# A change to a kernel

A Trainium2 kernel in raw Bass. Each change is traced through the code before it is run; then its result is given, and at the end why.

## The inputs

The reference program's inputs, by name, type and shape:

~~~text
x: float32 [2, 2048, 512]
ctx_768: float32 [2, 128, 384]
g_xattn: float32 [2]
g_ffn: float32 [2]
L0_xattn_Wq: float32 [512, 512]
L0_xattn_bq: float32 [512]
L0_xattn_Wkv: float32 [1024, 384]
L0_xattn_bkv: float32 [1024]
L0_xattn_Wo: float32 [512, 512]
L0_xattn_bo: float32 [512]
L0_ffn_w_router: float32 [512]
L0_ffn_W_qkv: float32 [1536, 512]
L0_ffn_W_out: float32 [512, 512]
L0_ffn_g1: float32 [512]
L0_ffn_g2: float32 [512]
L0_ffn_W1: float32 [1365, 512]
L0_ffn_W2: float32 [1365, 512]
L0_ffn_W3: float32 [512, 1365]
L1_xattn_Wq: float32 [512, 1024]
L1_xattn_Wk: float32 [384, 1024]
L1_xattn_Wv: float32 [384, 1024]
L1_xattn_Wo: float32 [1024, 512]
L1_xattn_bo: float32 [512]
L1_ffn_w1: float32 [2048, 512]
L1_ffn_conv_w: float32 [2048, 1, 3]
L1_ffn_conv_b: float32 [2048]
L1_ffn_w2: float32 [512, 2048]
~~~

## The kernel

This version passes the check below. Parts that the changes do not touch are left out, as marked.

~~~python
from contextlib import ExitStack, contextmanager
import numpy as np
import concourse.bass as bass
from concourse import mybir
ALU = mybir.AluOpType
ACT = mybir.ActivationFunctionType
AX = mybir.AxisListType
F32 = mybir.dt.float32
F32R = mybir.dt.float32r
BF16 = mybir.dt.bfloat16
I8 = mybir.dt.int8
I32 = mybir.dt.int32
P = 128
NB = 2
S = 2048
D = 512
KD = D // P
# ... lines 18 to 21 left out
TILE = 512
SUB = TILE // P
# ... lines 24 to 26 left out
GROUPS = H // HG
# ... lines 28 to 30 left out
DFF = int(D * 4 * 2 / 3)
# ... lines 32 to 42 left out
    def sem(name):
        handles.append(nc.alloc_semaphore(name=prefix + name))
        return handles[-1]
    yield sem
    nc.clear_and_free_semaphores(handles)
    nc.all_engine_barrier()
def need(eng, sem, value):
    if not (isinstance(value, int) and value <= 0):
        eng.wait_ge(sem, value)
def wait_apart(eng, sem, value, passed):
    eng.wait_ge(sem, value)
    eng.sem_inc(passed, 1)
def run_steps(eng, step, ahead, front=1):
    for s in range(front):
        step(s // 2, s % 2)
    pairs = (STEPS - front - ahead) // 2
    with eng.Fori(0, pairs) as i:
        if front == 1:
            step(i, 1)
            step(i + 1, 0)
        else:
            step(i + 1, 0)
            step(i + 1, 1)
    for s in range(front + 2 * pairs, STEPS):
        step(s // 2, s % 2)
def is_last(lap, par, n):
    return isinstance(lap, int) and 2 * lap + par >= STEPS - n
def tile_view(x):
    return x.rearrange("(b n c p) d -> b n p c d", b=NB, c=SUB, p=P)
def constants(nc, ctx, io):
    c = {}
    def sb(name, shape, dt):
# ... lines 75 to 81 stand in the diff
    made, loaded = ctx.enter_context(nc.semaphore("const_made")), ctx.enter_context(nc.semaphore("gates_loaded"))
    tanhs = ctx.enter_context(nc.semaphore("gates_tanh"))
    with nc.Block() as block:
        @block.sync
        def _(sp):
            for n, name in enumerate(("g_xattn", "g_ffn")):
                sp.dma_start(graw[:, 2 * n:2 * n + 2],
                             io[name].rearrange("(a n) -> a n", a=1).to_broadcast([P, 2])).then_inc(loaded, 16)
        @block.gpsimd
        def _(pool):
# ... lines 92 to 107 stand in the diff
        def _(act):
            act.wait_ge(loaded, 32)
            act.activation(gates[:, :], graw[:, :], ACT.Tanh).then_inc(tanhs, 1)
    return c
def context_tensors(nc, ctx, L):
    sb = lambda n, s, d: ctx.enter_context(nc.sbuf_tensor(L["name"] + n, s, d))
    QT, KZ = L["inner"] // P, P // L["dh"] if L["dh"] < P // 2 else 1
    kh, kl = (sb(n, [P, QT, NB, KZ, CTX], F32R) for n in ("k_high", "k_low"))
    return kh, kl, sb("V", [P, NB, L["inner"]], F32)
class ContextStage:
    def __init__(self, nc, ctx, sem, io, L, kept_tensors, ps):
        sb = lambda n, s: ctx.enter_context(nc.sbuf_tensor(L["name"] + n, s, F32))
        inner, MT = L["inner"], L["inner"] // P
        self.io, self.L, self.ps = io, L, ps
        self.kh, self.kl, self.V = kept_tensors
        self.cT, self.wk, self.wv = sb("ctxT", [P, KC, NB * CTX]), sb("wk", [P, KC, inner]), sb("wv", [P, KC, inner])
        self.kT, self.bk, self.bv = sb("kT", [P, MT, NB, CTX]), sb("bk", [P, MT]), sb("bv", [P, inner])
        self.loaded, self.made, self.kept_k, self.kept_v, self.zeroed, self.high, self.low = (
            sem("kv_" + n) for n in ("loaded", "made", "kept_k", "kept_v", "zeroed", "high", "low"))
        self.MT, self.NV = MT, NB * (inner // TILE)
        self.n_loads = 5 if L["bias"] else 3
        self.padded = L["dh"] < P // 2
        self.places = [(slice(r * L["dh"], (r + 1) * L["dh"]), r) for r in range(P // L["dh"])] if self.padded \
            else [(slice(0, P), 0)]
    def load(self, sp):
        rows = lambda x: x.rearrange("(k p) n -> p k n", p=P)
        io, L = self.io, self.L
        sp.dma_start(self.cT[:, :, :], rows(io["ctxT"])).then_inc(self.loaded, 16)
        sp.dma_start(self.wk[:, :, :], rows(io[L["wk"]])).then_inc(self.loaded, 16)
        sp.dma_start(self.wv[:, :, :], rows(io[L["wv"]])).then_inc(self.loaded, 16)
        if L["bias"]:
            sp.dma_start(self.bk[:, :], io["bk0"]).then_inc(self.loaded, 16)
            sp.dma_start(self.bv[:, :], io["bv0"].rearrange("(a n) -> a n", a=1).to_broadcast([P, L["inner"]]))\
              .then_inc(self.loaded, 16)
    def multiply(self, pe):
        pe.wait_ge(self.loaded, 16 * self.n_loads)
        for n in range(self.MT + self.NV):
            if n >= 4:
                need(pe, self.kept_k, min(n - 3, self.MT))
                need(pe, self.kept_v, n - 3 - self.MT)
# ... lines 148 to 155 left out
            mm.then_inc(self.made, 1)
    def keep_k(self, act):
        for n in range(self.MT):
            act.wait_ge(self.made, n + 1)
# ... lines 160 to 162 left out
            else:
                act.activation(self.kT[:, n, :, :], src, ACT.Copy).then_inc(self.kept_k, 1)
    def high_k(self, act):
        act.wait_ge(self.kept_k, self.MT)
        if self.padded:
            act.wait_ge(self.zeroed, 2)
        for rows, r in self.places:
            act.activation(self.kh[rows, :, :, r, :], self.kT[rows, :, :, :], ACT.Copy).then_inc(self.high, 1)
    def keep_v_biased(self, dve):
        for n in range(self.NV):
            b, h = divmod(n, self.NV // NB)
            dve.wait_ge(self.made, self.MT + n + 1)
            cols = slice(h * TILE, (h + 1) * TILE)
            dve.tensor_tensor(self.V[:, b, cols], self.ps[:, (self.MT + n) % 4, :], self.bv[:, cols], ALU.add)\
               .then_inc(self.kept_v, 1)
    def keep_v(self, act):
        for n in range(self.NV):
            b, h = divmod(n, self.NV // NB)
            act.wait_ge(self.made, self.MT + n + 1)
            act.activation(self.V[:, b, h * TILE:(h + 1) * TILE], self.ps[:, (self.MT + n) % 4, :], ACT.Copy)\
               .then_inc(self.kept_v, 1)
    def zero(self, pool):
        if self.padded:
            for part in (self.kh, self.kl):
                pool.memset(part[:, :, :, :, :].bitcast(F32), 0.0).then_inc(self.zeroed, 1)
    def low_k(self, pool):
        for i, (rows, r) in enumerate(self.places):
            pool.wait_ge(self.high, i + 1)
            pool.tensor_tensor(self.kl[rows, :, :, r, :], self.kT[rows, :, :, :],
                               self.kh[rows, :, :, r, :].bitcast(F32), ALU.subtract).then_inc(self.low, 1)
            pool.wait_ge(self.low, i + 1)
def attention(nc, io, cst, L, context=None):
    dh, inner = L["dh"], L["inner"]
    QT = inner // P
    QG = QT // GROUPS
    HT = P // dh
    name = L["name"]
    scale = float(dh) ** -0.5
    tg = cst["gates"][:, L["gate"]:L["gate"] + 1]
    with stage_semaphores(nc, name) as sem, ExitStack() as ctx:
        sb = lambda n, s, d=F32: ctx.enter_context(nc.sbuf_tensor(name + n, s, d))
        KZ = HT if dh < P // 2 else 1
        kh, kl, V = context or context_tensors(nc, ctx, L)
        wqh, wql, wo = sb("wq_high", [P, KD, inner], F32R), sb("wq_low", [P, KD, inner], F32R), sb("wo", [P, QT, D])
# ... lines 207 to 213 stand in the diff
        wq = oT[1][:, :, :].rearrange("p q n -> p (q n)").rearrange("p (k n) -> p k n", k=KD)
        pr = sb("probs", [P, HG, TILE])
        rz = sb("rz", [P, TILE])
        stats, mv = sb("stats", [P, SUB, BN]), sb("mv", [P, SUB, 2])
        var, rstd = sb("var", [P, SUB]), sb("rstd", [P, SUB])
        mx = sb("mx", [P, SUB, HG])
        m2 = sb("m2", [P, SUB, P], BF16)
        mT = sb("mT", [P, TILE], BF16)
        post = L["post"]
        if post == "route":
            wr = sb("w_router", [P, D])
            N2 = [sb(f"xn2_{i}", [P, SUB, D]) for i in range(2)]
            rt = [sb(f"router{i}", [P, SUB]) for i in range(2)]
            junk = sb("junk", [P, D])
            tgf = cst["gates"][:, 2:3]
        else:
            N2 = [sb(f"xq_{i}", [P, SUB, D], BF16) for i in range(2)]
            N8, xn = sb("xq8", [P, D], I8), sb("xn2", [P, D])
# ... lines 232 to 238 stand in the diff
        PJ = ctx.enter_context(nc.psum_tensor(name + "PJ", [P, TILE], F32))
        stage = None if context else ContextStage(nc, ctx, sem, io, L, (kh, kl, V), SC)
        TX = ctx.enter_context(nc.psum_tensor(name + "TX", [P, KD, P], F32))
        OB = ctx.enter_context(nc.psum_tensor(name + "OB", [P, TILE], F32))
        ZB = ctx.enter_context(nc.psum_tensor(name + "ZB", [P, TILE], F32))
        mps = SC[:, HG - 1, 0:TILE // 2].bitcast(BF16)
        w_in, b_in = sem("w_in"), sem("b_in")
        sp_passed, dve_passed = sem("sp_passed"), sem("dve_passed")
        x_in, r_in = sem("x_in"), [sem(f"r_in{i}") for i in range(2)]
        wq_hi, wq_lo = sem("wq_high"), sem("wq_low")
        stored = [sem(f"stored{i}") for i in range(2)]
        wo_ok, bo_ok, m2z = sem("wo_scaled"), sem("bo_scaled"), sem("m2_zeroed")
        ln_st, ln_mv, ln_var, ln_rs, ln_x = (sem(n) for n in ("ln_stats", "ln_mv", "ln_var", "ln_rstd", "ln_x"))
        x_tr, x_te, x_hi, x_lo = sem("x_transposed"), sem("xT_kept"), sem("xT_high"), sem("xT_low")
        q_mm, q_hi, q_ev = sem("q_made"), sem("q_high"), sem("q_ready")
        m_mm, m_mx, m_hi, m_lo, m_tr, m_te = (sem(n) for n in (
            "m_scores", "m_max", "m_hi", "m_lo", "m_transposed", "mT_ready"))
        s_mm, s_ex = sem("s_made"), sem("probs_ready")
        z_mm, pv, z_r, o_ok = sem("z_made"), sem("pv_made"), sem("rz_ready"), sem("oT_ready")
        w_mm, fin, biased = sem("out_made"), sem("x_added"), sem("res_biased")
        p_st, p_mv, p_var, p_rs, p_xn, p_done = (sem(n) for n in (
            "post_stats", "post_mv", "post_var", "post_rstd", "post_xn", "post_done"))
        p_am, p_ra, p_i8, p_bf = (sem(n) for n in ("post_amax", "post_ramax", "post_int8", "post_bf16"))
        x_dr, out_dr = tile_view(io[L["x"]]), tile_view(io[L["out"]])
        def heads_of(t):
            return [(t * HT + r, slice(0, P) if KZ > 1 else slice(r * dh, (r + 1) * dh), r if KZ > 1 else 0)
                    for r in range(HT)]
        PV = P // HG
        block = ctx.enter_context(nc.Block())
        @block.sync
        def _(sp):
# ... lines 270 to 277 stand in the diff
                sp.dma_start(bq[:, :], io["bq0"]).then_inc(w_in, 16)
            if stage:
                stage.load(sp)
            sp.wait_ge(x_tr, SUB)
            load_x(0, 1)
            sp.dma_start(wo[:, :, :], rows(io[L["wo"]])).then_inc(b_in, 16)
            sp.dma_start(bo[:, :], io[L["bo"]].rearrange("(a n) -> a n", a=1).to_broadcast([P, D])).then_inc(b_in, 16)
            if post == "route":
                sp.dma_start(wr[:, :], io["w_router"].rearrange("(a n) -> a n", a=1).to_broadcast([P, D]))\
                  .then_inc(b_in, 16)
            if post == "quantise":
# ... lines 289 to 297 stand in the diff
                n = 2 * lap + par
                wait_apart(sp, p_done, SUB * (n + 1), sp_passed)
                sp.dma_start(out_dr[par, lap], R[par][:, :, :]).then_inc(stored[par], 16)
                if post == "route":
                    sp.dma_start(tile_view(io["xn2_d"])[par, lap], N2[par][:, :, :]).then_inc(stored[par], 16)
                    sp.dma_start(io["scores_d"].rearrange("(b n c p) -> b n p c", b=NB, c=SUB, p=P)[par, lap],
                                 rt[par][:, :], allow_slow_non_contiguous=True).then_inc(stored[par], 16)
                else:
                    sp.dma_start(padded_tile_view(io["xq_d"])[par, lap], N2[par][:, :, :]).then_inc(stored[par], 16)
                    sp.dma_start(io["rs_d"][:, 1:S + 1].rearrange("b (n c p) -> b n p c", c=SUB, p=P)[par, lap],
                                 rt[par][:, :], allow_slow_non_contiguous=True).then_inc(stored[par], 16)
            def step(lap, par):
                n = 2 * lap + par
                wait_apart(sp, stored[par], 48 * (lap + 1), sp_passed)
                sp.dma_start(R[par][:, :, :], x_dr[par, lap]).then_inc(r_in[par], 16)
                if not is_last(lap, par, 3):
                    wait_apart(sp, x_tr, SUB * (n + 3), sp_passed)
                    load_x(lap + 1 + par, par ^ 1)
                if not (isinstance(lap, int) and n == 0):
                    store(lap - 1 + par, par ^ 1)
            run_steps(sp, step, 2)
            store(LAPS - 1, 1)
            for par in range(2):
                sp.wait_ge(stored[par], 48 * (LAPS + 1))
        @block.gpsimd
        def _(pool):
            pool.memset(m2[:, :, :], 0.0).then_inc(m2z, 1)
# ... lines 325 to 338 stand in the diff
                pool.tensor_tensor(rstd2[:, c:c + 1], var2[:, c:c + 1], cst["minus_half"][:, 0:1], ALU.pow)\
                    .then_inc(p_rs, 1)
            ln_rstd(0)
            for c in range(SUB):
                low_x(0, c)
            ln_rstd(1)
            for c in range(SUB):
                low_x(1, c)
            if stage:
                stage.low_k(pool)
            pool.wait_ge(b_in, 48 if post == "route" else 32)
            pool.tensor_scalar(bo[:, :], bo[:, :], tg, None, ALU.mult).then_inc(bo_ok, 1)
            pool.wait_ge(bo_ok, 1)
            def step(lap, par):
                n = 2 * lap + par
                first = isinstance(lap, int) and n == 0
                for c in range(SUB):
                    if c == 1 and not is_last(lap, par, 2):
                        ln_rstd(n + 2)
                    if c == SUB - 1 and not is_last(lap, par, 2):
                        for i in range(SUB - 1):
                            low_x(n + 2, i)
                    if not first:
                        post_rstd(n - 1, c)
                    if c == SUB - 1 and not is_last(lap, par, 2):
                        low_x(n + 2, SUB - 1)
                    if c < 2:
                        if c == 0:
                            pool.wait_ge(r_in[par], 16 * (lap + 1))
                        for i in (2 * c, 2 * c + 1):
                            pool.tensor_tensor(R[par][:, i, :], R[par][:, i, :], bo[:, :], ALU.add)\
                                .then_inc(biased, 1)
            run_steps(pool, step, 2, front=2)
            for c in range(SUB):
                post_rstd(STEPS - 1, c)
        @block.scalar
# ... lines 375 to 386 stand in the diff
                    act.activation(qh[:, m, :], PJ[:, :], ACT.Identity, bias=bq[:, m:m + 1]).then_inc(q_hi, 1)
                else:
                    act.activation(qh[:, m, :], PJ[:, :], ACT.Copy).then_inc(q_hi, 1)
            for c in range(SUB):
                keep_xT(0, c)
            act.wait_ge(w_in, 32 if L["bias"] else 16)
            for k in range(KD):
                act.activation(wqh[:, k, :], wq[:, k, :], ACT.Copy).then_inc(wq_hi, 1)
            for m in range(QT):
                keep_q(0, m)
            for c in range(SUB):
                keep_xT(1, c)
            if stage:
                stage.keep_k(act)
                stage.high_k(act)
            act.wait_ge(b_in, 48 if post == "route" else 32)
            for k in range(QT):
                act.activation(wo[:, k, :], wo[:, k, :], ACT.Copy, scale=tg).then_inc(wo_ok, 1)
            def step(lap, par):
                n = 2 * lap + par
                for j in range(GROUPS):
                    act.wait_ge(m_tr, GROUPS * n + j + 1)
                    act.activation(mT[:, :], mps, ACT.Copy).then_inc(m_te, 1)
                    for g in range(HG):
                        act.wait_ge(s_mm, H * n + HG * j + g + 1)
                        act.activation(pr[:, g, :], SC[:, g, :], ACT.Exp, scale=scale).then_inc(s_ex, 1)
                    if not is_last(lap, par, 1):
                        for t in range(QG):
                            keep_q(n + 1, QG * j + t)
                    if j == GROUPS - 1 and not is_last(lap, par, 2):
                        for c in range(SUB):
                            keep_xT(n + 2, c)
            run_steps(act, step, 2, front=2)
        @block.tensor
        def _(pe):
            ident = cst["ident"]
            def transpose_x(n, c):
                pe.wait_ge(ln_x, SUB * n + c + 1)
                need(pe, x_te, SUB * n + c)
                for k in range(KD):
                    mm = pe.transpose(TX[:, k, :], X[:, c, k * P:(k + 1) * P], ident[:, :])
                mm.then_inc(x_tr, 1)
            def project_q(n, par, m):
                pe.wait_ge(x_hi, SUB * (n + 1))
                pe.wait_ge(x_lo, SUB * (n + 1))
                need(pe, q_ev, QT * n + m)
                for k in range(KD):
                    for w, x in ((wqh, xh), (wql, xh), (wqh, xl)):
                        mm = pe.matmul(PJ[:, :], w[:, k, m * P:(m + 1) * P], x[:, k, :],
                                       start=k == 0 and x is xh and w is wqh, stop=k == KD - 1 and x is xl)
# ... lines 437 to 445 left out
            def scores_for_max(n, par, j):
                pe.wait_ge(q_ev, QT * n + QG * (j + 1))
                for t in range(QG):
                    i = QG * j + t
# ... lines 450 to 459 left out
            def weigh(n, par, j, t):
                if t:
                    pe.wait_ge(o_ok, QT * n + QG * j + t)
# ... lines 463 to 480 left out
            def step(lap, par):
                n = 2 * lap + par
                first = isinstance(lap, int) and n == 0
                last = is_last(lap, par, 1)
                for j in range(GROUPS):
# ... lines 486 to 490 left out
                    for t in range(QG):
                        i = QG * j + t
# ... lines 493 to 497 left out
                    if not last:
                        need(pe, fin, SUB * (n - 1) + j)
                        project_q(n + 1, par ^ 1, QG * j)
# ... lines 501 to 505 left out
                    need(pe, o_ok, QT * n + QG * j)
                    for g in range(HG):
                        mm = pe.matmul(ZB[g * PV:(g + 1) * PV, :], cst["ones"][:, 0:PV], pr[:, g, :],
                                       start=True, stop=True)
                    mm.then_inc(z_mm, 1)
                    if QG > 1 and not last:
                        project_q(n + 1, par ^ 1, QG * j + 1)
# ... lines 513 to 518 left out
                    if not first:
                        if j == 0:
                            pe.wait_ge(wo_ok, QT)
                        if not last:
                            pe.wait_ge(q_ev, QT * (n + 1) + QG * (j + 1))
# ... lines 524 to 528 left out
                    if not first:
# ... lines 530 to 532 left out
                    if QG > 1:
# ... lines 534 to 539 left out
        def _(dve):
# ... lines 541 to 554 left out
            def add_out(n, lap, par, c):
                dve.wait_ge(w_mm, SUB * n + c + 1)
                dve.wait_ge(biased, SUB * n + c + 1)
                dve.tensor_tensor(R[par][:, c, :], PJ[:, :], R[par][:, c, :], ALU.add).then_inc(fin, 1)
                dve.wait_ge(fin, SUB * n + c + 1)
                dve.bn_stats(st2[:, c, :], R[par][:, c, :]).then_inc(p_st, 1)
                wait_apart(dve, p_st, SUB * n + c + 1, dve_passed)
                dve.bn_aggr(mv2[:, c, :], st2[:, c, :]).then_inc(p_mv, 1)
                dve.wait_ge(p_mv, SUB * n + c + 1)
                dve.tensor_scalar(var2[:, c:c + 1], mv2[:, c, 1:2], LN_EPS, None, ALU.add).then_inc(p_var, 1)
            def route(n, lap, par, c):
                k = SUB * n + c + 1
                dve.wait_ge(p_rs, k)
                if c == 0:
                    dve.wait_ge(stored[par], 48 * (lap + 1))
                dve.tensor_scalar(N2[par][:, c, :], R[par][:, c, :], mv2[:, c, 0:1], rstd2[:, c:c + 1],
                                  ALU.subtract, ALU.mult).then_inc(p_xn, 1)
                dve.wait_ge(p_xn, k)
                dve.tensor_tensor_reduce(junk[:, :], N2[par][:, c, :], wr[:, :], 1.0, 0.0, ALU.mult, ALU.add,
                                         rt[par][:, c:c + 1])
                dve.scalar_tensor_tensor(out=R[par][:, c, :], in0=N2[par][:, c, :], scalar=tgf, in1=R[par][:, c, :],
                                         op0=ALU.mult, op1=ALU.add).then_inc(p_done, 1)
            def quantise(n, lap, par, c):
                k = SUB * n + c + 1
                dve.wait_ge(p_rs, k)
                if c == 0:
                    dve.wait_ge(stored[par], 48 * (lap + 1))
# ... lines 582 to 587 left out
                dve.tensor_scalar(rt[par][:, c:c + 1], am[:, c:c + 1], 1e-5, 1.0 / 127, ALU.max, ALU.mult)\
                   .then_inc(p_ra, 1)
                dve.wait_ge(p_ra, 2 * k - 1)
                dve.reciprocal(ra[:, c:c + 1], rt[par][:, c:c + 1]).then_inc(p_ra, 1)
# ... lines 592 to 594 left out
                dve.tensor_copy(N2[par][:, c, :], N8[:, :]).then_inc(p_done, 1)
# ... lines 596 to 613 left out
            for m in range(QT):
                keep_q_low(0, m)
            if stage:
                stage.keep_v_biased(dve)
            def maxima(k):
                dve.wait_ge(m_mm, k + 1)
                dve.tensor_reduce(mx[:, :, :], SC[:, :, :].rearrange(
                    "p c (g x) -> p c g x" if KZ > 1 else "p g (c x) -> p c g x", x=CTX),
                    AX.X, ALU.max).then_inc(m_mx, 1)
                dve.wait_ge(m_mx, k + 1)
                need(dve, m_tr, k)
                m = m2[:, :, :].rearrange("p c (g x) -> p c g x", g=HG)
                dve.tensor_copy(m[:, :, :, 0], mx[:, :, :]).then_inc(m_hi, 1)
                dve.wait_ge(m_hi, k + 1)
                dve.tensor_tensor(m[:, :, :, 1], mx[:, :, :], m[:, :, :, 0], ALU.subtract).then_inc(m_lo, 1)
            def divide(n, par, j, t):
                dve.wait_ge(pv, QT * n + QG * j + t + 1)
                dve.tensor_tensor(oT[par][:, QG * j + t, :], OB[:, :], rz[:, :], ALU.mult).then_inc(o_ok, 1)
            maxima(0)
            def step(lap, par):
                n = 2 * lap + par
                first = isinstance(lap, int) and n == 0
                ahead, last = not is_last(lap, par, 2), is_last(lap, par, 1)
                for j in range(GROUPS):
                    k = GROUPS * n + j + 1
                    if not last:
                        keep_q_low(n + 1, QG * j)
                    if j < GROUPS - 1 or not last:
                        maxima(k)
                    if QG > 1 and not last:
                        keep_q_low(n + 1, QG * j + 1)
                    dve.wait_ge(z_mm, k)
# ... lines 646 to 651 stand in the diff
                        ln_stats(n + 2, lap + 1, par)
                    if ahead and j == 2:
# ... lines 654 to 660 stand in the diff
            run_steps(dve, step, 2, front=2)
            for c in range(SUB):
                add_out(STEPS - 1, LAPS - 1, 1, c)
                finish(STEPS - 1, LAPS - 1, 1, c)
LAYER0 = dict(name="A_", dh=32, inner=512, bias=True, gate=0, wk="WkT0", wv="WvT0", wq="WqT0", wo="WoT0", bo="bo0",
              x="x", out="x1_d", post="route")
LAYER1 = dict(name="D_", dh=64, inner=1024, bias=False, gate=1, wk="Wk1", wv="Wv1", wq="Wq1", wo="Wo1", bo="bo1",
              x="x1_d", out="x3_d", post="quantise")
def layout(a):
    a = {k: np.asarray(v) for k, v in a.items()}
    c = np.ascontiguousarray
    kv = a["L0_xattn_Wkv"].reshape(H, 2, 32, DC)
    bkv = a["L0_xattn_bkv"].reshape(H, 2, 32)
    return {
        "x": c(a["x"].reshape(NB * S, D)), "ctxT": c(a["ctx_768"].reshape(NB * CTX, DC).T),
        "g_xattn": a["g_xattn"], "g_ffn": a["g_ffn"],
        "WqT0": c(a["L0_xattn_Wq"].T), "bq0": c(a["L0_xattn_bq"].reshape(KD, P).T), "WoT0": c(a["L0_xattn_Wo"].T), "bo0": a["L0_xattn_bo"],
        "WkT0": c(kv[:, 0].reshape(D, DC).T), "WvT0": c(kv[:, 1].reshape(D, DC).T),
        "bk0": c(bkv[:, 0].reshape(KD, P).T), "bv0": c(bkv[:, 1].reshape(D)),
        "w_router": a["L0_ffn_w_router"], "WqkvT": c(a["L0_ffn_W_qkv"].T), "WoutT": c(a["L0_ffn_W_out"].T),
        "g1": a["L0_ffn_g1"], "g2": a["L0_ffn_g2"], "W1T": c(a["L0_ffn_W1"].T), "W2T": c(a["L0_ffn_W2"].T),
        "W3T": c(a["L0_ffn_W3"].T),
        "Wq1": a["L1_xattn_Wq"], "Wk1": a["L1_xattn_Wk"], "Wv1": a["L1_xattn_Wv"], "Wo1": c(a["L1_xattn_Wo"].reshape(GROUPS, HG, 2, 32, D).transpose(0, 2, 1, 3, 4).reshape(H * 64, D)),
        "bo1": a["L1_xattn_bo"],
        "w1T": c(a["L1_ffn_w1"].T), "w2T": c(a["L1_ffn_w2"].T), "conv_w": c(a["L1_ffn_conv_w"].reshape(MC, P, 3).transpose(1, 0, 2)),
        "conv_b": c(a["L1_ffn_conv_b"].reshape(MC, P).T),
    }
def choose_tokens(nc, io, cst, idx, xs, base, prefetch, context):
    NC = S // P
    with stage_semaphores(nc, "B_") as sem, ExitStack() as ctx:
        sb = lambda n, s, d=F32: ctx.enter_context(nc.sbuf_tensor("B_" + n, s, d))
        s_row, s_rc = sb("s_row", [P, NB, S]), sb("s_rc", [NB * NC, P])
        s_col, parts, rank = sb("s_col", [P, NB * NC]), sb("parts", [P, NB * NC, 3]), sb("rank", [P, NB * NC])
        junk, junk2 = sb("junk", [P, S]), sb("junk2", [P, P])
        before, places = sb("before", [P, P]), sb("places", [P, CAP])
# ... lines 696 to 701 left out
        zeroed, counted, ranked, hots = sem("zeroed"), sem("counted"), sem("ranked"), sem("hots")
# ... lines 703 to 705 left out
        with nc.Block() as block:
# ... lines 707 to 730 left out
            def _(dve):
                dve.memset(parts[:, :, :], 0.0).then_inc(zeroed, 1)
# ... lines 733 to 737 left out
                dve.wait_ge(zeroed, 1)
# ... lines 739 to 781 left out
def choice_layer(nc, io, cst, context):
    NS = NB * HALVES
    HD = D // H
    QT = D // P
    scale = float(HD) ** -0.5
    tgf = cst["gates"][:, 2:3]
    with stage_semaphores(nc, "C_") as sem, ExitStack() as ctx:
        sb = lambda n, s, d=F32: ctx.enter_context(nc.sbuf_tensor("C_" + n, s, d))
        idx = sb("idx", [P, NS], mybir.dt.uint32)
        xs, base = sb("xs", [P, NS, D]), sb("base", [P, NS, D])
        wqkv, wout = sb("wqkv", [P, KD, 3 * D]), sb("wout", [P, KD, D])
        w1, w2 = sb("w1", [P, KD, DFF]), sb("w2", [P, KD, DFF])
        gf = sb("g_rows", [P, 2, D])
        maskf, mask = sb("maskf", [P, 2, P]), sb("mask", [P, 2, P], BF16)
        w_in = sem("weights_in")
        def prefetch(sp):
            rows = lambda x: x.rearrange("(k p) n -> p k n", p=P)
            for n, g in enumerate(("g1", "g2")):
                sp.dma_start(gf[:, n, :], io[g].rearrange("(a n) -> a n", a=1).to_broadcast([P, D])).then_inc(w_in, 16)
# ... lines 801 to 806 left out
        hn, hT = sb("hn", [P, NS, D]), sb("hT", [P, KD, SEL])
# ... lines 808 to 810 left out
        def norm_dve(dve, x, g, tag, stat, ve, sc, out):
# ... lines 812 to 815 left out
            dve.tensor_scalar(ss[:, :], ss[:, :], 1.0 / D, RMS_EPS, ALU.mult, ALU.add).then_inc(ve, 1)
# ... lines 817 to 830 left out
        made, ev, q_low, kz_zero = sem("qkv_made"), sem("qkv_kept"), sem("q_low"), sem("kz_zeroed")
# ... lines 832 to 837 left out
        with nc.Block() as block:
# ... lines 839 to 853 left out
            def _(pe):
                pe.wait_ge(w_in, 16 * 7)
                transpose_pe(pe, out, turned)
                for n in range(3 * QT):
# ... lines 858 to 861 left out
                    for k in range(KD):
# ... lines 863 to 865 left out
                        else:
                            c = n - 2 * QT
                            mm = pe.matmul(PS[:, n % 8, :], hT[:, k, c * P:(c + 1) * P], wqkv[:, k, 2 * D:3 * D],
                                           start=k == 0, stop=k == KD - 1)
                    mm.then_inc(made, 1)
            @block.scalar
            def _(act):
                for k in range(KD):
                    act.wait_ge(turned, k + 1)
                    act.activation(hT[:, k, :], PS[:, k, :], ACT.Copy).then_inc(kept, 1)
                for n in range(3 * QT):
                    act.wait_ge(made, n + 1)
                    out = qh[:, n, :] if n < QT else kv[:, n - QT, :]
                    act.activation(out, PS[:, n % 8, :], ACT.Copy).then_inc(ev, 1)
# ... lines 880 to 891 left out
        with nc.Block() as block:
            @block.tensor
            def _(pe):
# ... lines 895 to 911 left out
                for n, (b, j) in enumerate(units):
# ... lines 913 to 921 left out
                    need(pe, s_ex, HG * n)
# ... lines 923 to 934 left out
                    need(pe, o_ok, n)
                    for out, lhs in ((ZB, lambda f, h: cst["ones"][:, 0:HD]), (OB, lambda f, h: V[:, b * HALVES + h, f])):
# ... lines 937 to 943 left out
            def _(act):
                def split_k(n):
                    b, j = units[n]
                    for g in range(HG):
                        act.activation(kzh[n % 2][rows(g), g, :], kT[rows(g), j, b * CAP:(b + 1) * CAP], ACT.Copy)\
# ... lines 949 to 951 left out
                for n in range(len(units)):
                    act.wait_ge(m_tr, n + 1)
                    act.activation(mT[:, :], mps, ACT.Copy).then_inc(m_te, 1)
                    for g in range(HG):
                        act.wait_ge(s_mm, HG * n + g + 1)
                        need(act, pv, n)
# ... lines 958 to 961 left out
            def _(pool):
                for n, (b, j) in enumerate(units):
                    if n >= 2:
                        pool.wait_ge(s_mm, HG * (n - 1))
                    for g in range(HG):
                        pool.wait_ge(kz_h, HG * n + g + 1)
                        need(pool, kz_l, HG * n + g)
# ... lines 969 to 971 left out
            def _(dve):
                def maxima(n):
# ... lines 974 to 979 left out
                    need(dve, m_tr, n)
# ... lines 981 to 995 left out
        w3, gT = sb("w3", [P, MF, D]), sb("gated_rows", [P, MF, SEL])
        made, added, based = sem("o_made"), sem("o_added"), sem("o_based")
        stat, ve, sc, out, turned, kept = (sem("3" + n) for n in ("stat", "var", "rstd", "normed", "turned", "hT"))
        with nc.Block() as block:
# ... lines 1000 to 1006 left out
            def _(pe):
                for n in range(NS):
# ... lines 1009 to 1011 left out
                    mm.then_inc(made, 1)
                transpose_pe(pe, out, turned)
            @block.vector
            def _(dve):
                for n in range(NS):
                    dve.wait_ge(made, n + 1)
# ... lines 1018 to 1026 left out
            def _(act):
                for k in range(KD):
                    act.wait_ge(turned, k + 1)
                    act.activation(hT[:, k, :], PS[:, k, :], ACT.Copy).then_inc(kept, 1)
# ... lines 1031 to 1092 left out
def ternary_layer(nc, io, cst):
    tg = cst["gates"][:, 3:4]
    with stage_semaphores(nc, "E_") as sem, ExitStack() as ctx:
        sb = lambda n, s, d=F32: ctx.enter_context(nc.sbuf_tensor("E_" + n, s, d))
        w1q, w2q = sb("w1q", [P, KD, DH2], BF16), sb("w2q", [P, MC, D], BF16)
        cw, cb, mean = sb("cw", [P, MC, 3]), sb("cb", [P, MC]), sb("mean", [P, 2])
        with ExitStack() as c1:
# ... lines 1100 to 1109 left out
            PIECE = KD * DH2 // 4
            pieces = [slice(q * PIECE, (q + 1) * PIECE) for q in range(4)]
            first, second = slice(0, 2 * PIECE), slice(2 * PIECE, 4 * PIECE)
            with nc.Block() as block:
# ... lines 1114 to 1122 left out
                def _(pe):
                    pe.wait_ge(summed, 2)
                    pe.matmul(sps[:, 0, 0:1], cst["ones"][:, :], tot[:, 0:1], start=True, stop=False)
                    pe.matmul(sps[:, 0, 0:1], cst["ones"][:, :], part[:, :], start=False, stop=True).then_inc(spread, 1)
                    pe.wait_ge(summed, 3)
                    pe.matmul(sps[:, 1, 0:1], cst["ones"][:, :], tot[:, 1:2], start=True, stop=True).then_inc(spread, 1)
# ... lines 1129 to 1132 left out
                def _(act):
# ... lines 1134 to 1139 left out
                    act.activation(sizes[:, first], wf[0][:, first], ACT.Abs, accum_out=part[:, :]).then_inc(summed, 1)
# ... lines 1141 to 1147 left out
                def _(dve):
# ... lines 1149 to 1151 left out
                    for i, wq in enumerate((w1q, w2q)):
                        flat = wq[:, :, :].rearrange("p k n -> p (k n)")
                        dve.wait_ge(spread, i + 1)
                        dve.tensor_scalar(mean[:, i:i + 1], sps[:, i, 0:1], 1.0 / (DH2 * D), 1e-5, ALU.mult, ALU.max)\
# ... lines 1156 to 1166 left out
        XQ, HQ = [sb(f"xq{i}", [P, SUB, D], BF16) for i in range(2)], [sb(f"hq{i}", [2, D], BF16) for i in range(2)]
        XT = [sb(f"xT{i}", [P, KD, TILE + 2], BF16) for i in range(2)]
        RS = [sb(f"rs{i}", [P, TILE + 2]) for i in range(2)]
        R = [sb(f"res{i}", [P, SUB, D]) for i in range(2)]
# ... lines 1171 to 1176 left out
        pb = lambda n, s, d=F32: ctx.enter_context(nc.psum_tensor("E_" + n, s, d))
        HP, TX = pb("HP", [P, 2, TILE]), pb("TX", [P, KD, TILE], BF16)
# ... lines 1179 to 1182 left out
        xq_in, rs_in, r_in, stored = ([sem(f"{n}{i}") for i in range(2)] for n in ("xq_in", "rs_in", "r_in", "stored"))
        x_tr, x_te, h_tr = sem("x_transposed"), sem("xT_ready"), sem("h_transposed")
# ... lines 1185 to 1191 left out
        xq_dr = padded_tile_view(io["xq_d"])
        left = io["xq_d"][:, 0:S, :].rearrange("b (n r) d -> b n r d", r=TILE)
        right = io["xq_d"][:, 2:S + 2, :].rearrange("b (n r) d -> b n r d", r=TILE)
        rs_l = io["rs_d"][:, 0:S].rearrange("b (n a r) -> b n a r", a=1, r=TILE)
        rs_r = io["rs_d"][:, 2:S + 2].rearrange("b (n a r) -> b n a r", a=1, r=TILE)
        block = ctx.enter_context(nc.Block())
        @block.sync
        def _(sp):
# ... lines 1200 to 1206 left out
            def step(lap, par):
# ... lines 1208 to 1213 left out
                wait_apart(sp, stored[par], 16 * (lap + 1), sp_passed)
# ... lines 1215 to 1217 left out
            def store(lap, par):
                wait_apart(sp, o_ok, SUB * (2 * lap + par + 1), sp_passed)
                sp.dma_start(out_dr[par, lap], R[par][:, :, :]).then_inc(stored[par], 16)
            for par in range(2):
                sp.sem_inc(stored[par], 16)
# ... lines 1223 to 1225 left out
            for par in range(2):
                sp.wait_ge(stored[par], 16 * (LAPS + 1))
        @block.tensor
        def _(pe):
            identb, ident = cst["identb"], cst["ident"]
            def turn(n, lap, par):
                need(pe, a2_ok, n - 1)
                pe.wait_ge(xq_in[par], 48 * (lap + 1))
                for k in range(KD):
                    for c in range(SUB):
                        mm = pe.transpose(TX[:, k, c * P:(c + 1) * P], XQ[par][:, c, k * P:(k + 1) * P], identb[:, :])
# ... lines 1237 to 1240 left out
            def edges(n, par):
                pe.wait_ge(x_te, 2 * n + 2)
                need(pe, q8, SUB * (n - 1))
# ... lines 1244 to 1248 left out
            def project_out(n, c, half):
                if half == 0:
                    pe.wait_ge(qb, SUB * n + c + 1)
                    need(pe, o_ok, SUB * n + c - 1)
# ... lines 1253 to 1256 left out
            def turn_max(n):
                pe.wait_ge(amx, n + 1)
                pe.wait_ge(x_te, 2 * n + 2)
# ... lines 1260 to 1269 left out
            edges(0, 0)
            def step(lap, par):
                n = 2 * lap + par
                first = isinstance(lap, int) and n == 0
                for m in range(MC):
                    if not first and m == AT["turn_max"]:
                        turn_max(n - 1)
                    if not first and m == AT["spread"]:
# ... lines 1278 to 1280 left out
                    for c, at in enumerate(AT["out"]):
                        if not first and m in (at, at + 1):
                            project_out(n - 1, c, m - at)
                    need(pe, h_s, MC * n + m - 1)
# ... lines 1285 to 1288 left out
                if not is_last(lap, par, 1):
                    edges(n + 1, par ^ 1)
# ... lines 1291 to 1297 left out
        def _(pool):
            def step(lap, par):
                n = 2 * lap + par
                pool.wait_ge(hh_ok, n + 1)
                for m in range(MC):
                    need(pool, t2, MC * n + m - NBUF + 1)
                    pool.tensor_tensor(hs[m % NBUF][:, 0:TILE + 2:TILE + 1], hh[:, m, :], cst["ones"][:, 0:2],
# ... lines 1305 to 1307 left out
        def _(act):
            def keep_xT(n, par):
                act.wait_ge(x_tr, n + 1)
                act.activation(XT[par][:, :, 0:TILE], TX[:, :, :], ACT.Copy).then_inc(x_te, 1)
                act.wait_ge(h_tr, n + 1)
                act.activation(XT[par][:, :, TILE:TILE + 2], ht, ACT.Copy).then_inc(x_te, 1)
            def to_bf16(n, c):
                act.wait_ge(q8, SUB * n + c + 1)
                need(act, o_mm, SUB * (n - 1) + c + 1)
                toks = slice(c * P, (c + 1) * P)
                act.activation(yb[:, :, toks], y8[:, :, toks], ACT.Copy).then_inc(qb, 1)
            keep_xT(0, 0)
            def step(lap, par):
                n = 2 * lap + par
                first = isinstance(lap, int) and n == 0
                for m in range(MC + 1):
                    if m < MC:
                        act.wait_ge(h_s, MC * n + m + 1)
                        need(act, sil, MC * n + m - NBUF + 1)
                        act.activation(cv[m % NBUF][:, :], hs[m % NBUF][:, 1:TILE + 1], ACT.Identity,
                                       bias=cb[:, m:m + 1], scale=cw[:, m, 1:2]).then_inc(cen, 1)
                    if m:
                        act.wait_ge(t2, MC * n + m)
                        if m == 1:
                            need(act, q8, SUB * (n - 1))
                        act.activation(Y[par][:, m - 1, :], cv[(m - 1) % NBUF][:, :], ACT.Silu).then_inc(sil, 1)
                    if not first and m in AT["quant"]:
# ... lines 1335 to 1341 left out
        def _(dve):
            def halo(n, lap, par):
                dve.wait_ge(hb_mm, n + 1)
                dve.wait_ge(rs_in[par], 32 * (lap + 1))
                need(dve, h_halo, MC * n)
# ... lines 1347 to 1358 left out
            def biggest(n, par):
                dve.wait_ge(sil, MC * (n + 1))
                need(dve, am_tr, n)
                dve.tensor_reduce(am[:, :], Y[par][:, :, :].rearrange("p m t -> p t m"), AX.X, ALU.max,
                                  apply_absolute_value=True).then_inc(amx, 1)
            def units(n):
# ... lines 1365 to 1370 left out
                need(dve, sp_mm, n)
                dve.reciprocal(ru[:, :], un[:, :]).then_inc(ru_ok, 1)
                dve.tensor_scalar(f2[:, :], un[:, :], mean[:, 1:2], tg, ALU.mult, ALU.mult).then_inc(f_ok, 1)
            def quantise(n, par, c):
                dve.wait_ge(sp_mm, n + 1)
                need(dve, qb, SUB * (n - 1) + c + 1)
# ... lines 1377 to 1380 left out
            def add_out(n, lap, par, c):
                dve.wait_ge(o_mm, SUB * n + c + 1)
                dve.wait_ge(r_in[par], 16 * (lap + 1))
                dve.scalar_tensor_tensor(out=R[par][:, c, :], in0=OP[:, c % 2, :], scalar=f2[:, c:c + 1], in1=R[par][:, c, :],
                                         op0=ALU.mult, op1=ALU.add).then_inc(o_ok, 1)
            halo(0, 0, 0)
            def step(lap, par):
                n = 2 * lap + par
                first = isinstance(lap, int) and n == 0
                for m in range(MC + 1):
                    if not first and m in AT["quant"]:
# ... lines 1392 to 1394 left out
                    if m < MC:
                        dve.wait_ge(h_mm, MC * n + m + 1)
                        need(dve, cen, MC * n + m - NBUF + 1)
                        dve.tensor_tensor(hs[m % NBUF][:, 1:TILE + 1], HP[:, m % 2, :], RS[par][:, 1:TILE + 1],
                                          ALU.mult).then_inc(h_s, 1)
                    if not first and m == AT["units"]:
# ... lines 1401 to 1403 left out
                    if not first and m in AT["add"]:
                        add_out(n - 1, lap - 1 + par, par ^ 1, AT["add"].index(m))
# ... lines 1406 to 1413 left out
            for c in range(SUB):
                add_out(STEPS - 1, LAPS - 1, 1, c)
_OUT_SHAPE = (NB, S, D)
# ... lines 1417 to 1425 left out
def kernel(**inputs):
# ... lines 1427 to 1429 left out
    arrays, io = {}, {}
# ... lines 1431 to 1433 left out
        io[name] = nc.dram_tensor(f"in_{name}", a.shape, mybir.dt.from_np(a.dtype), kind="ExternalInput").ap()
    for name, shape, dt in (("x1_d", [NB * S, D], F32), ("xn2_d", [NB * S, D], F32), ("scores_d", [NB * S], F32),
                            ("x3_d", [NB * S, D], F32), ("xq_d", [NB, S + 2, D], BF16), ("rs_d", [NB, S + 2], F32)):
        io[name] = nc.dram_tensor(name, shape, dt, kind="Internal").ap()
    io["out"] = nc.dram_tensor("out_0", [NB * S, D], F32, kind="ExternalOutput").ap()
# ... lines 1439 to 1441 left out
~~~

## The check

Each version is built for the chip and then run in the instruction-level simulator with its race detector on. The run must end, and the outputs must be finite and agree with the reference within bounds. A version can fail by a data race, a semaphore race, a deadlock, NaN or inf, wrong values, a read of memory that it has not written, or a refusal by the build. The simulator fills memory that was never written with NaN and refuses most reads of bytes that still belong to an earlier tile.

## Change 1, to the kernel above

~~~diff
--- before.py
+++ after.py
@@ -75,7 +75,7 @@
         c[name] = ctx.enter_context(nc.sbuf_tensor(name, shape, dt))
         return c[name]
     ident, identb = sb("ident", [P, P], F32), sb("identb", [P, P], BF16)
-    ones, minus = sb("ones", [P, P], F32), sb("minus", [P, P], BF16)
+    ones = sb("ones", [P, P], F32)
     pick = sb("pick", [P, HG, P], BF16)
     half = sb("minus_half", [P, SUB], F32)
     graw, gates = sb("gates_raw", [P, 4], F32), sb("gates", [P, 4], F32)
@@ -92,16 +92,15 @@
             pool.memset(ident[:, :], 0.0).then_inc(made, 1)
             pool.memset(identb[:, :], 0.0).then_inc(made, 1)
             pool.memset(ones[:, :], 1.0).then_inc(made, 1)
-            pool.memset(minus[:, :], -1.0).then_inc(made, 1)
             pool.memset(half[:, :], -0.5).then_inc(made, 1)
             pool.memset(pick[:, :, :], -1.0).then_inc(made, 1)
-            pool.wait_ge(made, 6)
+            pool.wait_ge(made, 5)
             for m in (ident, identb):
                 pool.affine_select(out=m[:, :], in_=m[:, :], compare_op=ALU.not_equal, fill=1.0, base=0,
                                    pattern=[[-1, P]], channel_multiplier=1).then_inc(made, 1)
             pool.affine_select(out=pick[:, :, :], in_=pick[:, :, :], compare_op=ALU.is_ge, fill=0.0, base=0,
                                pattern=[[-P // HG, HG], [0, P]], channel_multiplier=1).then_inc(made, 1)
-            pool.wait_ge(made, 9)
+            pool.wait_ge(made, 8)
             pool.affine_select(out=pick[:, :, :], in_=pick[:, :, :], compare_op=ALU.is_ge, fill=0.0, base=1,
                                pattern=[[P // HG, HG], [0, P]], channel_multiplier=-1).then_inc(made, 1)
         @block.scalar
@@ -207,7 +206,7 @@
         bq, bo = sb("bq", [P, QT]), sb("bo", [P, D])
         X = sb("x", [P, SUB, D])
         R = [sb(f"res{i}", [P, SUB, D]) for i in range(2)]
-        xt = sb("xT", [P, KD, P])
+        xt = [sb(f"xT{i}", [P, KD, P]) for i in range(2)]
         xh, xl = sb("xT_high", [P, KD, TILE], F32R), sb("xT_low", [P, KD, TILE], F32R)
         qh, ql = sb("q_high", [P, QT, TILE], F32R), sb("q_low", [P, QT, TILE], F32R)
         oT = [sb(f"oT{i}", [P, QT, TILE]) for i in range(2)]
@@ -232,7 +231,8 @@
             am = sb("amax", [P, SUB])
             ra = sb("ramax", [P, SUB])
             rt = [sb(f"rs{i}", [P, SUB]) for i in range(2)]
-            zb, zf, zeroed, edges = sb("zero_row", [1, D], BF16), sb("zero", [1, 1]), sem("zeroed"), sem("edges")
+            zb, zf = N2[1][0:1, 0, :], rt[1][0:1, 0:1]
+            zeroed, edges = sem("zeroed"), sem("edges")
         st2, mv2 = sb("stats2", [P, SUB, BN]), sb("mv2", [P, SUB, 2])
         var2, rstd2 = sb("var2", [P, SUB]), sb("rstd2", [P, SUB])
         SC = ctx.enter_context(nc.psum_tensor(name + "SC", [P, HG, TILE], F32))
@@ -270,8 +270,6 @@
             rows = lambda x: x.rearrange("(k p) n -> p k n", p=P)
             def load_x(lap, par):
                 sp.dma_start(X[:, :, :], x_dr[par, lap]).then_inc(x_in, 16)
-            for par in range(2):
-                sp.sem_inc(stored[par], 48)
             load_x(0, 0)
             sp.dma_start(wq, rows(io[L["wq"]])).then_inc(w_in, 16)
             if L["bias"]:
@@ -289,9 +287,11 @@
                 sp.wait_ge(zeroed, 2)
                 for b in range(NB):
                     for t in (0, S + 1):
-                        sp.dma_start(io["xq_d"][b, t:t + 1, :], zb[:, :]).then_inc(edges, 16)
-                        sp.dma_start(io["rs_d"][b:b + 1, t:t + 1], zf[:, :]).then_inc(edges, 16)
+                        sp.dma_start(io["xq_d"][b, t:t + 1, :], zb).then_inc(edges, 16)
+                        sp.dma_start(io["rs_d"][b:b + 1, t:t + 1], zf).then_inc(edges, 16)
                 sp.wait_ge(edges, 16 * 4 * NB)
+            for par in range(2):
+                sp.sem_inc(stored[par], 48)
             sp.wait_ge(x_tr, 2 * SUB)
             load_x(1, 0)
             def store(lap, par):
@@ -325,14 +325,14 @@
             if stage:
                 stage.zero(pool)
             if post == "quantise":
-                pool.memset(zb[:, :], 0.0).then_inc(zeroed, 1)
-                pool.memset(zf[:, :], 0.0).then_inc(zeroed, 1)
+                pool.memset(zb, 0.0).then_inc(zeroed, 1)
+                pool.memset(zf, 0.0).then_inc(zeroed, 1)
             def ln_rstd(n):
                 pool.wait_ge(ln_var, n + 1)
                 pool.tensor_tensor(rstd[:, :], var[:, :], cst["minus_half"][:, :], ALU.pow).then_inc(ln_rs, 1)
             def low_x(n, c):
                 pool.wait_ge(x_hi, SUB * n + c + 1)
-                pool.tensor_tensor(xl[:, :, c * P:(c + 1) * P], xt[:, :, :], xh[:, :, c * P:(c + 1) * P].bitcast(F32),
+                pool.tensor_tensor(xl[:, :, c * P:(c + 1) * P], xt[c % 2][:, :, :], xh[:, :, c * P:(c + 1) * P].bitcast(F32),
                                    ALU.subtract).then_inc(x_lo, 1)
             def post_rstd(n, c):
                 pool.wait_ge(p_var, SUB * n + c + 1)
@@ -375,12 +375,12 @@
         def _(act):
             def keep_xT(n, c):
                 act.wait_ge(x_tr, SUB * n + c + 1)
-                need(act, x_lo, SUB * n + c)
-                act.activation(xt[:, :, :], TX[:, :, :], ACT.Copy).then_inc(x_te, 1)
+                need(act, x_lo, SUB * n + c - 1)
+                act.activation(xt[c % 2][:, :, :], TX[:, :, :], ACT.Copy).then_inc(x_te, 1)
                 act.wait_ge(x_te, SUB * n + c + 1)
                 if c == 0:
                     need(act, q_mm, QT * n)
-                act.activation(xh[:, :, c * P:(c + 1) * P], xt[:, :, :], ACT.Copy).then_inc(x_hi, 1)
+                act.activation(xh[:, :, c * P:(c + 1) * P], xt[c % 2][:, :, :], ACT.Copy).then_inc(x_hi, 1)
             def keep_q(n, m):
                 act.wait_ge(q_mm, QT * n + m + 1)
                 if L["bias"]:
@@ -646,6 +646,8 @@
                     dve.reciprocal(rz[:, :], ZB[:, :]).then_inc(z_r, 1)
                     dve.wait_ge(z_r, k)
                     divide(n, par, j, 0)
+                    if QG == 1 and not first:
+                        add_out(n - 1, lap - 1 + par, par ^ 1, j)
                     if not first and j:
                         finish(n - 1, lap - 1 + par, par ^ 1, j - 1)
                     if ahead and j == 1:
@@ -654,7 +656,7 @@
                         ln_apply(n + 2, par)
                     if QG > 1:
                         divide(n, par, j, 1)
-                    if not first:
+                    if QG > 1 and not first:
                         add_out(n - 1, lap - 1 + par, par ^ 1, j)
                 if not first:
                     finish(n - 1, lap - 1 + par, par ^ 1, SUB - 1)
~~~

### Trace

1. The hunks, in order.
 - `constants`: drops the `minus` tile and its memset; the waits on `made` go from 6 and 9 to 5 and 8.
 - `attention` tiles: `xt` becomes two tiles of `[P, KD, P]` F32.
 - `quantise` branch: `zb` and `zf` become views of `N2[1]` and `rt[1]`.
 - Sync queue: the two `sp.sem_inc(stored[par], 48)` move to after the `edges` wait; the edge DMAs use the views.
 - Pool: the memsets use the views; `low_x` reads `xt[c % 2]`.
 - Scalar: `keep_xT` waits for `x_lo` one lower and uses `xt[c % 2]`.
 - Vector: for `QG == 1`, `add_out` moves to just after `divide(n, par, j, 0)`; for `QG > 1` it stays.

2. Counting `made`: the memsets left are ident, identb, ones, half, pick, so 5. Two `affine_select` on the identities and one on pick give 8. The last one rewrites pick after `wait_ge(made, 8)`. All producers are on one queue and each wait equals the full total so far, so no subset can meet it. Both counts close.

3. Does anything still read `cst["minus"]`? No printed line does. `pick` is filled with -1.0 and cut to a band of `P // HG` = 32 partitions per g, which fits the high and low maxima stored at `m[:, :, :, 0]` and `[..., 1]`. It can therefore serve as the negated spread by itself. The matmuls that spread the maximum are in left-out lines, so this stays a small open risk.

4. Space, since `xt` grows by 2048 bytes. `maxima` gives `TILE` = 4·CTX, so CTX = 128. Layer D, bytes per partition:
 - wq_high/wq_low 32768, wo 16384, k_high/k_low 16384, V 8192: 73728.
 - bq 32, bo 2048, X 8192, R 16384, xt 4096, xh/xl 16384: 120864.
 - qh/ql 32768, oT 32768, pr 8192, rz 2048: 196640.
 - statistics about 224 (BN taken as 6), m2 and mT 2048, N2 8192, N8 512, xn 2048, am/ra/rt 64, second statistics 160: 209888.
 - constants 512 + 256 + 512 + 1024 + 48: 212240.

 The Trainium skill's SBUF page gives about 208 KiB usable, 212992 bytes. That leaves 752. Rounding the small tiles up to 32 bytes costs under 200. The removed zero row (1024) and `minus` (256) pay for most of the growth. It fits on these numbers, with a narrow margin; D must get its `context` from outside, because `wk` and `wv` would not fit even before the change.

5. `xt` ring. Let i = SUB·n + c. SUB is 4, even, so `c % 2` equals `i % 2` across tiles. The write of `xt[i % 2]` overwrites data that `low_x` i-2 reads. That read is complete at `x_lo` = i-1, exactly `need(act, x_lo, SUB * n + c - 1)`.
 - i = 0 and 1: values -1 and 0, skipped by `need`, both tiles fresh.
 - i = 2: waits 1, so low_x(0) has read xt[0].
 - i = 4 (n=1, c=0): waits 3, so low_x(2) is done.
 - last, i = 4·STEPS-1: waits i-1, covering i-2.

 The scalar engine's own read of `xt` at i-2 preceded `x_hi`, which low_x i-2 waited for, so it is covered too.

6. Does the looser wait expose `xh` or `xl`? `xh` column c was last read by pool in low_x i-4; `x_lo` ≥ i-1 covers it. PE reads both in `project_q(n-1)`; `need(act, q_mm, QT * n)` at c == 0 precedes all columns, and `low_x` follows `x_hi`. `TX` is still protected by `need(pe, x_te, SUB * n + c)` and `wait_ge(x_tr, ...)`. No open access here.

7. Zero views. Shapes: `N2[1][0:1, 0, :]` is `[1, D]` BF16 against `xq_d[b, t:t+1, :]`, and `rt[1][0:1, 0:1]` is `[1, 1]` F32 against `rs_d[b:b+1, t:t+1]`. `N2` and `rt` are defined earlier in the same branch. Pool memsets SBUF, which is legal. Pool writes the bytes, `zeroed` reaches 2, and sync then issues the DMAs.

8. Can the vector engine overwrite the zeros before the edge DMAs read them? Its first writes to `N2[1]` and `rt[1]` are in `quantise` for n = 1, c = 0, behind `dve.wait_ge(stored[par], 48 * (lap + 1))`, value 48. That 48 can only come from the moved `sem_inc`, since the first store of par 1 is behind `p_done`. The `sem_inc` follows `sp.wait_ge(edges, 16 * 4 * NB)` = 128, and 8 DMAs of 16 give 128. The Trainium skill's DMA page says the full count means the data landed. The chain memset, `zeroed`, DMA, `edges`, `stored[1]`, vector write is complete.

9. Does the late `sem_inc` create a deadlock? Before it, sync waits only for `x_tr` ≥ 4 (PE, tile 0), `zeroed` and `edges`. Tile 0's transposes need `x_in` and the layer norm, not `stored`. The first vector `stored` wait is in `finish` for tile 0, during step 1. Sync's own first `wait_apart(stored[0], 48)` comes after its increment. Totals stay 48 plus 48 per lap, and the final `48 * (LAPS + 1)` matches.

10. Moved `add_out`, layer A (QG = 1). At (n, j) the vector engine has already done `keep_q_low(n + 1, j)`, `maxima(k)`, `reciprocal` and `divide`. It now waits `w_mm` ≥ 4(n-1)+j+1. PE's waits ahead of that projection include `wo_ok`, `q_ev` ≥ QT·(n+1)+j+1, `fin` ≥ 4(n-1)+j, `o_ok` and the probabilities, all supplied by then. What the vector engine now does later is `finish(j-1)`, `ln_stats` at j = 1 and `ln_apply` at j = 2. Only `transpose_x` needs `ln_x`, and its call site is left out. The scalar engine consumes these transposes at `j == GROUPS - 1`, and `ln_apply` at j = 2 is before the vector engine's j = 3 wait. A cycle would need a transpose ahead of the j = 2 projection; nothing printed shows that.

11. `biased` ≥ 4(n-1)+j+1 comes from pool's previous step. Pool at c = 1 waits `ln_var` for n+2, issued by the vector engine in j = 1 after `add_out(1)` and `finish(0)`; `finish(0)` needs post_rstd(n-1, 0), pool's c = 0. At c = 3 pool waits for `x_hi` of n+2, columns 0..2; scalar then needs `x_lo` up to 4(n+2)+1 for c = 2, which low_x(0) supplies. For column 3 it needs 4(n+2)+2, and low_x(1) supplies it. No cycle.

12. `PJ` after the move: PE's `need(pe, fin, SUB * (n - 1) + j)` before `project_q` requires add_out of j-1; at j = 0 of the next step it asks 4n, which is add_out(n-1, 3). The scalar reads of PJ precede `q_hi`, then `q_ev`, then the projection. `R`, `st2`, `mv2`, `var2` and `rstd2` are indexed by c, so add_out(j) and finish(j-1) touch different columns. `add_out(n, 0)` comes after `finish(n-1, 3)`.

13. Forecast: a pass. The riskiest new access is the vector write into `N2[1]` over the zero row, closed by the `sem_inc` placed after `sp.wait_ge(edges, 16 * 4 * NB)`. Remaining doubt: the 752-byte margin (H), an unseen use of `minus` (H), and the unseen transpose position (D).

Verdict before the run: it passes the check (chance of passing: 87 in 100).

### Result

The version passed the check.

## Why change 1 passed

A near version was refused by the build:

~~~text
AssertionError: ran out of SBUF while allocating tensor D_zero_row (dt.bfloat16[1, 512]); need 1024B, have 368B (base=228976, top=229344)
  line 1441, in kernel: program(nc, io)
  line 1426, in program: attention(nc, io, cst, LAYER1, context)
  line 235, in attention: zb, zf, zeroed, edges = sb("zero_row", [1, D], BF16), sb("zero", [1, 1]), sem("zeroed"), sem("edges")
  line 203, in <lambda>: sb = lambda n, s, d=F32: ctx.enter_context(nc.sbuf_tensor(name + n, s, d))
~~~

From that version to this one (the hunks that bear on the fault; 2 others are left out):

~~~diff
--- before.py
+++ after.py
@@ -76,5 +76,5 @@
         return c[name]
     ident, identb = sb("ident", [P, P], F32), sb("identb", [P, P], BF16)
-    ones, minus = sb("ones", [P, P], F32), sb("minus", [P, P], BF16)
+    ones = sb("ones", [P, P], F32)
     pick = sb("pick", [P, HG, P], BF16)
     half = sb("minus_half", [P, SUB], F32)
@@ -233,5 +232,6 @@
             ra = sb("ramax", [P, SUB])
             rt = [sb(f"rs{i}", [P, SUB]) for i in range(2)]
-            zb, zf, zeroed, edges = sb("zero_row", [1, D], BF16), sb("zero", [1, 1]), sem("zeroed"), sem("edges")
+            zb, zf = N2[1][0:1, 0, :], rt[1][0:1, 0:1]
+            zeroed, edges = sem("zeroed"), sem("edges")
         st2, mv2 = sb("stats2", [P, SUB, BN]), sb("mv2", [P, SUB, 2])
         var2, rstd2 = sb("var2", [P, SUB]), sb("rstd2", [P, SUB])
@@ -271,6 +271,4 @@
             def load_x(lap, par):
                 sp.dma_start(X[:, :, :], x_dr[par, lap]).then_inc(x_in, 16)
-            for par in range(2):
-                sp.sem_inc(stored[par], 48)
             load_x(0, 0)
             sp.dma_start(wq, rows(io[L["wq"]])).then_inc(w_in, 16)
@@ -290,7 +288,9 @@
                 for b in range(NB):
                     for t in (0, S + 1):
-                        sp.dma_start(io["xq_d"][b, t:t + 1, :], zb[:, :]).then_inc(edges, 16)
-                        sp.dma_start(io["rs_d"][b:b + 1, t:t + 1], zf[:, :]).then_inc(edges, 16)
+                        sp.dma_start(io["xq_d"][b, t:t + 1, :], zb).then_inc(edges, 16)
+                        sp.dma_start(io["rs_d"][b:b + 1, t:t + 1], zf).then_inc(edges, 16)
                 sp.wait_ge(edges, 16 * 4 * NB)
+            for par in range(2):
+                sp.sem_inc(stored[par], 48)
             sp.wait_ge(x_tr, 2 * SUB)
             load_x(1, 0)
@@ -326,6 +326,6 @@
                 stage.zero(pool)
             if post == "quantise":
-                pool.memset(zb[:, :], 0.0).then_inc(zeroed, 1)
-                pool.memset(zf[:, :], 0.0).then_inc(zeroed, 1)
+                pool.memset(zb, 0.0).then_inc(zeroed, 1)
+                pool.memset(zf, 0.0).then_inc(zeroed, 1)
             def ln_rstd(n):
                 pool.wait_ge(ln_var, n + 1)
~~~

The easiest place to break was SBUF space in layer D, because `xt` becomes two tiles and adds 2048 bytes per partition. The near version also doubled `xt` but kept `sb("zero_row", [1, D], BF16)`. Its message says that this row needs 1024 bytes and has 368, from base 228976 to top 229344. Dropping `minus` (256 bytes) alone would leave 624, still too little. What keeps the build alive is `zb, zf = N2[1][0:1, 0, :], rt[1][0:1, 0:1]`, which allocates nothing. The rule comes from the message: a `[1, D]` tile takes its full free size, and the top is fixed. After `rt`, only `st2`, `mv2`, `var2` and `rstd2` follow in SBUF, about 160 bytes if BN is 6.

Borrowing these bytes opens a second risk: `quantise` for tile 1 could overwrite the zeros before the edge DMAs read them. Its `dve.wait_ge(stored[par], 48 * (lap + 1))` needs the 48 given by `sp.sem_inc(stored[par], 48)`, now placed after `sp.wait_ge(edges, 16 * 4 * NB)`, which is 128 from 8 DMAs of 16. The Trainium skill's DMA page says that the full count means the data has landed. A run with the increment left early was not run.

On a chip. No chip run of this version is shown, and a pass in the simulator leaves that open.

The trace in hindsight. The forecast was right. Steps 4, 8 and 9 decided it: space, order of the borrowed bytes, and no deadlock from the late increment. Step 4 is false in "That leaves 752". From the message, 229344 - 228976 = 368; adding 256 for `minus` gives 624, and taking 160 for the second statistics leaves about 464 bytes (BN as 6). Its conclusion that the tiles fit stands. Step 3 is false in "a band of `P // HG` = 32 partitions per g": the last `affine_select`, with `base=1` and `channel_multiplier=-1`, keeps only p <= 32g + 1, so two partitions per g are left, 32g and 32g + 1, which match the high and low maxima. The pass closes three doubts: the margin, an unseen use of `minus` (step 3), and the unseen position of `transpose_x` (step 10). Steps 3, 10 and 11 rested partly on left-out lines, and step 4 on a guessed BN.

To carry over. When a nearly full SBUF layout doubles one tile and pays by turning small tiles into views of a later-used buffer, add up the bytes against the real top, then check that the buffer's first normal writer waits for the full completion of every DMA that reads the borrowed bytes.
